# A change to a kernel

A Trainium2 kernel in Tile for eight cores. Each change is traced through the code before it is run; then its result is given, and at the end why.

## The inputs

From the reference program:

~~~python
kernel_name = 'mk_conv_seq_d2_conv_nchw64_r2_2a6a9c'
~~~

The reference program's inputs, by name, type and shape, before any split over the cores:

~~~text
x: bfloat16 [8, 32, 128, 128]
L0_conv_conv_w: bfloat16 [72, 32]
L0_conv_bn_gamma: bfloat16 [72]
L0_conv_bn_beta: bfloat16 [72]
L0_conv_bn_mean: bfloat16 [72]
L0_conv_bn_var: bfloat16 [72]
L0_conv_lamb_l: bfloat16 [32]
L0_conv_lamb_h: bfloat16 [32]
L0_conv_inside_all: bfloat16 [32, 1, 1]
L1_conv_w1: bfloat16 [32, 32, 20, 20]
~~~

## The kernel

This version passes the check below.

~~~python
import numpy as np
import ml_dtypes
from concourse import mybir, bass, libnrt
import concourse.tile as tile
dt = mybir.dt
AF = mybir.ActivationFunctionType
ALU = mybir.AluOpType
BF = dt.bfloat16
F32 = dt.float32
AX = mybir.AxisListType
KS = [[0, 1, 2, 18, 19, 0], [3, 4, 5, 15, 16, 17], [6, 7, 8, 12, 13, 14], [8, 9, 10, 10, 11, 12]]
HOME = {}
for _b in range(4):
    for _s in range(6):
        HOME.setdefault(KS[_b][_s], (_b, _s))
WCOLS = list(range(0, 33)) + list(range(95, 128))
CHUNKS = [3, 6, 6, 6, 7, 7, 7]
def input_shard_spec():
    return {"x": (("core_a", "core_b", "hbm"), None, None, None)}
def _to_rank0(arm):
    rank = arm.logical % 8
    phys = libnrt.logical_to_physical_core_id(arm.logical - rank, arm.node_id_4, trn_type="TRN2")
    mask = libnrt.get_dma_mask_from_physical(arm.pa.phys, phys)
    pa = libnrt.PhysicalAddress.from_phys(phys)
    return rank, phys, mask, pa.rid, pa.pnc
def _reflect(d):
    P = np.zeros((128, 128))
    for a in range(128):
        s = a + d
        s = -s if s < 0 else (254 - s if s > 127 else s)
        P[a, s] = 1
    return P
def _blur(n):
    g = np.exp(-0.5 * np.arange(-4, 5, dtype=np.float64) ** 2)
    g /= g.sum()
    B = np.zeros((n, n))
    for a in range(n):
        for t in range(9):
            B[a, min(max(a + t - 4, 0), n - 1)] += g[t]
    return B
def _consts():
    bf = lambda a: np.ascontiguousarray(a).astype(ml_dtypes.bfloat16)
    om = 2 * np.pi / 128
    k = np.arange(20)
    h = np.arange(128)
    al = om * np.outer(k, h + 0.5) + np.pi / 4
    be = om * np.outer(k, h + 0.5)
    A = np.stack([np.stack([np.cos(al) @ _reflect(i - 1), np.sin(al) @ _reflect(i - 1)]) for i in range(3)])
    A = A.reshape(120, 128).T
    c1 = np.zeros((2, 64, 2, 2, 120))
    for i2 in range(2):
        c1[i2, :, :, i2, :] = A.reshape(64, 2, 120)
    c1 = c1.reshape(128, 480)
    k2s = np.array(list(range(20)) + [0])
    Bm = np.stack([np.stack([(np.cos(be) @ _reflect(j - 1))[k2s], -(np.sin(be) @ _reflect(j - 1))[k2s]]) for j in range(3)])
    c2 = Bm.transpose(3, 1, 0, 2).reshape(128, 126)
    s = 2 * np.cos(om * (k[:, None] + k[None]) / 2 + np.pi / 4) * 0.5 / 16384
    cs = np.zeros((4, 32, 6, 21))
    for b in range(4):
        for sl in range(6):
            cs[b, :, sl, :] = s[KS[b][sl]][k2s]
    cs = cs.reshape(128, 126)
    maskg = np.zeros((4, 32, 8))
    for c in range(32):
        maskg[:, c, c // 4] = 1
    maskg = maskg.reshape(128, 8)
    rep = np.tile(np.eye(32), (1, 4))
    KR = np.kron(_blur(8), _blur(32)).T.reshape(2, 128, 256).transpose(1, 0, 2).reshape(128, 512)
    mask = (np.abs(np.fft.fftfreq(128)) <= 0.25) * 1.0
    G = _blur(128)
    k21 = np.arange(21)
    a21 = om * np.outer(k21, h)
    cw = (np.cos(a21) @ G.T) * mask
    sw = (np.sin(a21) @ G.T) * mask
    bw = np.zeros((20, 2, 2, 66))
    bw[:, 0, 0] = cw[:20][:, WCOLS]
    bw[:, 0, 1] = -sw[:20][:, WCOLS]
    bw[:, 1, 0] = -sw[1:21][:, WCOLS]
    bw[:, 1, 1] = -cw[1:21][:, WCOLS]
    bw = bw.reshape(20, 264)
    ch = np.cos(a21) @ G.T
    sh = np.sin(a21) @ G.T
    E = np.zeros((6, 21, 3, 2, 2, 2, 64))
    for p in range(3):
        for i2 in range(2):
            for q, t in enumerate((ch, sh)):
                E[2 * p + i2, :, p, q, :, i2, :] = t.reshape(21, 64, 2).transpose(0, 2, 1)
    E = E.reshape(126, 12 * 128)
    f32 = lambda a: np.ascontiguousarray(a).astype(np.float32)
    return dict(c1=bf(c1), c2=bf(c2), cs=f32(cs), maskg=f32(maskg), rep=bf(rep), KR=bf(KR), bw=bf(bw), E=bf(E), idn=f32(np.eye(128)))
def kernel(tc, ins, outs):
    nc = tc.nc
    out = outs[0]
    K = {n: nc.inline_tensor(a, name="cst_" + n) for n, a in _consts().items()}
    def load(pool, name, eng, dtype):
        t = pool.tile(list(K[name].shape), dtype, name="t_" + name)
        eng.dma_start(out=t[:], in_=K[name][:, :])
        return t
    with tc.sbuf_pool(name="sb", bufs=1) as sb, tc.sbuf_pool(name="wk", bufs=3) as wk:
        xt = sb.tile([128, 16, 2, 128], BF, name="xt")
        xsrc = ins["x"][:, :, :, :].flatten().rearrange("(g p f) -> p g f", p=128, f=256)
        c1 = load(sb, "c1", nc.scalar, BF)
        for q in range(4):
            eng = nc.sync if q % 2 == 0 else nc.scalar
            eng.dma_start(out=xt[:, 4 * q : 4 * q + 4].rearrange("p g r w -> p g (r w)"), in_=xsrc[:, 4 * q : 4 * q + 4])
        c2 = load(sb, "c2", nc.sync, BF)
        cwt = sb.tile([72, 32], BF, name="cwt")
        nc.sync.dma_start(out=cwt[:], in_=ins["L0_conv_conv_w"][:, :])
        bnp = sb.tile([72, 4], BF, name="bnp")
        for n, nm in enumerate(("gamma", "beta", "mean", "var")):
            nc.sync.dma_start(out=bnp[:, n : n + 1], in_=ins["L0_conv_bn_" + nm][:].rearrange("(p f) -> p f", f=1))
        lam = sb.tile([32, 3], BF, name="lam")
        nc.sync.dma_start(out=lam[:, 0:1], in_=ins["L0_conv_lamb_l"][:].rearrange("(p f) -> p f", f=1))
        nc.sync.dma_start(out=lam[:, 1:2], in_=ins["L0_conv_lamb_h"][:].rearrange("(p f) -> p f", f=1))
        nc.sync.dma_start(out=lam[:, 2:3], in_=ins["L0_conv_inside_all"][:, :, :].rearrange("c a b -> c (a b)"))
        rep = load(sb, "rep", nc.scalar, BF)
        maskg = load(sb, "maskg", nc.scalar, F32)
        idn = load(sb, "idn", nc.scalar, F32)
        csc = load(sb, "cs", nc.scalar, F32)
        W = sb.tile([128, 32, 6, 20], BF, name="W")
        w1 = ins["L1_conv_w1"][:, :, :, :]
        n = 0
        for b in range(4):
            s = 0
            while s < 6:
                e = s + 1
                while e < 6 and KS[b][e] == KS[b][e - 1] + 1:
                    e += 1
                k0 = KS[b][s]
                eng = nc.sync if n % 2 == 0 else nc.scalar
                eng.dma_start(
                    out=W[32 * b : 32 * b + 32, :, s:e, :].rearrange("p o s k -> p o (s k)"),
                    in_=w1[:, :, k0 : k0 + e - s, :].rearrange("i o s k -> i o (s k)"),
                )
                n += 1
                s = e
        KR = load(sb, "KR", nc.sync, BF)
        bw = load(sb, "bw", nc.scalar, BF)
        E = load(sb, "E", nc.sync, BF)
        S = sb.tile([128, 126, 2, 4], BF, name="S")
        nc.gpsimd.memset(S[:], 0.0)
        ones = sb.tile([128, 128], BF, name="ones")
        nc.vector.memset(ones[:], 1.0)
        ysb = []
        nimg = []
        for c, g in enumerate(CHUNKS + [0]):
            ni = 6 * g if g else 4
            y = sb.tile([128, ni // 2, 2, 128], BF, name=f"y{c}")
            nc.gpsimd.memset(y[:].rearrange("p a r w -> p (a r) w")[:, :, 32:96], 0.0)
            ysb.append(y)
            nimg.append(ni)
        T = []
        for c, ni in enumerate(nimg):
            t = sb.tile([20, ni * 21 + 1], BF, name=f"T{c}")
            nc.vector.memset(t[:], 0.0)
            T.append(t)
        U = sb.tile([128, 32, 3, 2, 20], BF, name="U")
        with tc.psum_pool(name="ps1", bufs=1) as ps:
            bnf = sb.tile([72, 4], F32, name="bnf")
            nc.vector.tensor_copy(bnf[:], bnp[:])
            sc = sb.tile([72, 2], F32, name="sc")
            nc.vector.tensor_scalar(sc[:, 0:1], bnf[:, 3:4], 1e-5, None, ALU.add)
            nc.scalar.activation(sc[:, 1:2], sc[:, 0:1], AF.Sqrt)
            nc.vector.reciprocal(sc[:, 0:1], sc[:, 1:2])
            nc.vector.tensor_tensor(sc[:, 0:1], sc[:, 0:1], bnf[:, 0:1], ALU.mult)
            cw2 = sb.tile([72, 33], F32, name="cw2")
            nc.vector.tensor_scalar(cw2[:, 0:32], cwt[:], sc[:, 0:1], None, ALU.mult)
            nc.vector.tensor_tensor(sc[:, 1:2], sc[:, 0:1], bnf[:, 2:3], ALU.mult)
            nc.vector.tensor_tensor(cw2[:, 32:33], bnf[:, 1:2], sc[:, 1:2], ALU.subtract)
            pt = ps.tile([33, 72], F32, name="pt", tag="m", bufs=2)
            nc.tensor.transpose(pt[:], cw2[:], idn[0:72, 0:72])
            cwT = sb.tile([33, 72], F32, name="cwT")
            nc.scalar.copy(cwT[:], pt[:])
            pl = ps.tile([128, 3], F32, name="pl", tag="m", bufs=2)
            nc.tensor.matmul(pl[:], rep[:], lam[:], start=True, stop=True)
            pv = sb.tile([128, 3], F32, name="pv")
            nc.scalar.copy(pv[:], pl[:])
            al = sb.tile([128, 3], F32, name="al")
            nc.vector.tensor_tensor(al[:, 1:2], pv[:, 2:3], pv[:, 0:1], ALU.mult)
            nc.vector.tensor_tensor(al[:, 0:1], al[:, 1:2], pv[:, 0:1], ALU.add)
            nc.vector.tensor_scalar(al[:, 2:3], al[:, 1:2], -1.0, None, ALU.mult)
            ma = sb.tile([128, 8], F32, name="ma")
            nc.vector.tensor_scalar(ma[:], maskg[:], al[:, 0:1], None, ALU.mult)
            prod = sb.tile([128, 9, 9], F32, name="prod")
            nc.vector.memset(prod[:], 0.0)
            nc.vector.tensor_scalar(prod[:, 4, 8:9], pv[:, 1:2], 1.0, None, ALU.add)
            pooled = sb.tile([33, 128], F32, name="pooled")
            nc.vector.memset(pooled[32:33, :], 1.0)
            for g in range(8):
                pu = ps.tile([128, 2, 240], F32, name="pu", tag="pu", bufs=3)
                for a in range(2):
                    for r in range(2):
                        nc.tensor.matmul(pu[:, a], xt[:, 2 * g + a, r, :], c1[:, 240 * r : 240 * r + 240], start=r == 0, stop=r == 1)
                dst = U[:, 4 * g : 4 * g + 4].rearrange("p a i c k -> p (a i c k)")
                if g % 2 == 0:
                    nc.vector.tensor_copy(dst, pu[:].rearrange("p a c -> p (a c)"))
                else:
                    nc.scalar.copy(dst, pu[:].rearrange("p a c -> p (a c)"))
            pm = ps.tile([32, 128], F32, name="pm", tag="m", bufs=2)
            nc.tensor.matmul(pm[:], U[:, :, 1, 0, 0], ones[:], start=True, stop=True)
            c0 = float(np.float32(np.cos(np.pi / 4)).astype(ml_dtypes.bfloat16))
            nc.scalar.activation(pooled[0:32, :], pm[:], AF.Copy, scale=1.0 / (16384.0 * c0))
            pf = ps.tile([128, 72], F32, name="pf", tag="m", bufs=2)
            nc.tensor.matmul(pf[:], pooled[:], cwT[:], start=True, stop=True)
            th = sb.tile([128, 72], F32, name="th")
            nc.scalar.activation(th[:], pf[:], AF.Tanh)
            nc.vector.tensor_tensor(
                prod[:, :, 0:8],
                th[:].rearrange("p (g t) -> p t g", g=8),
                ma[:].rearrange("p (o g) -> p o g", o=1).broadcast_to([128, 9, 8]),
                ALU.mult,
            )
            f = sb.tile([128, 9], F32, name="f")
            nc.vector.tensor_reduce(f[:], prod[:], AX.X, ALU.add)
            Z = ps.tile([128, 3, 512], F32, name="Z")
            for i in range(3):
                for b in range(4):
                    for s in range(6):
                        for c in range(2):
                            nc.tensor.matmul(
                                Z[32 * b : 32 * b + 32, i, 63 * s : 63 * s + 63],
                                U[:, :, i, c, KS[b][s]],
                                c2[:, 63 * c : 63 * c + 63],
                                start=c == 0,
                                stop=c == 1,
                            )
            def ztap(i, j):
                return Z[:, i, 0:378].rearrange("p (s j k) -> p s j k", s=6, j=3)[:, :, j, :]
            X = sb.tile([128, 6, 21], F32, name="X")
            nc.vector.tensor_scalar(X[:], ztap(0, 0), f[:, 0:1], None, ALU.mult)
            for t in range(1, 9):
                nc.vector.scalar_tensor_tensor(X[:], ztap(t // 3, t % 3), f[:, t : t + 1], X[:], ALU.mult, ALU.add)
            xdc = X[0:32, 0:6:5, 0:21:20]
            nc.vector.scalar_tensor_tensor(xdc, ztap(1, 1)[0:32, 0:6:5, 0:21:20], al[0:32, 2:3], xdc, ALU.mult, ALU.add)
            Y = sb.tile([128, 126], F32, name="Y")
            nc.vector.tensor_tensor(Y[:], X[:].rearrange("p s k -> p (s k)"), csc[:], ALU.mult)
            for b in range(4):
                sl = slice(32 * b, 32 * b + 32)
                nc.vector.tensor_tensor(S[sl, :, 0, b], Y[sl, :], Y[sl, ::-1], ALU.add)
                nc.vector.tensor_tensor(S[sl, :, 1, b], Y[sl, :], Y[sl, ::-1], ALU.subtract)
            P = ps.tile([96, 42, 8], F32, name="P", tag="m", bufs=2)
            for m in range(21):
                for s in range(6):
                    cg, hf = (s, 0) if s < 3 else (5 - s, 1)
                    nc.tensor.matmul(
                        P[32 * cg : 32 * cg + 32, 21 * hf + m, :],
                        W[:, :, s, m % 20],
                        S[:, 21 * s + m].rearrange("p a b -> p (a b)"),
                        start=True,
                        stop=True,
                    )
            Pm = sb.tile([96, 42, 4], F32, name="Pm")
            nc.scalar.copy(Pm[:], P[:, :, 4:8])
            O = sb.tile([96, 42, 4], BF, name="O")
            nc.vector.tensor_tensor(O[:], P[:, :, 0:4], Pm[:, ::-1, :], ALU.subtract)
        G = sb.tile([128, 2, 3, 42, 4], BF, name="G")
        nc.gpsimd.memset(G[:], 0.0)
        with tc.collective(replica_groups=[list(range(8))], shared_outs=[G[:]], sems=1) as cc:
            for arm in tc.SwitchCoreId([mybir.EngineType.Pool], n=256):
                rank, phys, mask, rid, pnc = _to_rank0(arm)
                b4 = 32 * (rank % 4)
                eng = [e for e in range(16) if mask >> e & 1][:6]
                cc.remote_dma_fused([
                    bass.RemoteDMATransfer(
                        dma_engine_mask=(1 << eng[2 * cg]) | (1 << eng[2 * cg + 1]),
                        srcs=[O[32 * cg : 32 * cg + 32].rearrange("p l b -> p (l b)")],
                        dsts=[bass.Dst(G[b4 : b4 + 32, rank // 4, cg].rearrange("p l b -> p (l b)"), rid=rid, pnc=pnc, write_sem=cc.sems[0].sem)],
                        alu_op=bass.HOSTGEN_ALU_COPY,
                    )
                    for cg in range(3)
                ])
                if rank == 0:
                    cc.wait_inc(cc.sems[0], 48, acquire=[G[:]])
        with tc.psum_pool(name="ps2", bufs=1) as ps:
            oflat = out[:, :, :, :].flatten().rearrange("(g p f) -> p g f", p=128, f=256)
            i0 = 0
            for c, ni in enumerate(nimg):
                for hh in range(2):
                    pT = ps.tile([20, 10, ni], F32, name="pT", tag="pT", bufs=2)
                    for kk in range(10):
                        b, s = HOME[10 * hh + kk]
                        cg, hf = (s, 0) if s < 3 else (5 - s, 1)
                        for bh in range(2):
                            nc.tensor.matmul(
                                pT[:, kk],
                                G[:, bh, cg, 21 * hf : 21 * hf + 20, b],
                                KR[:, 256 * bh + i0 : 256 * bh + i0 + ni],
                                start=bh == 0,
                                stop=bh == 1,
                            )
                    nc.vector.tensor_copy(
                        T[c][:, 0 : 21 * ni].rearrange("p (n k) -> p n k", k=21)[:, :, 1 + 10 * hh : 11 + 10 * hh],
                        pT[:].rearrange("p k n -> p n k"),
                    )
                gi = min(6, ni)
                ng = ni // gi
                V = wk.tile([126, 7, 2, 66], BF, name="V", tag="V", bufs=2)
                for g0 in range(0, ng, 3):
                    gn = min(3, ng - g0)
                    pv_ = ps.tile([126, 3, 132], F32, name="pV", tag="pV", bufs=2)
                    for g in range(gn):
                        for sh in range(2):
                            a = (g0 + g) * gi
                            nc.tensor.matmul(
                                pv_[0 : 21 * gi, g],
                                T[c][:, 21 * a + 1 - sh : 21 * (a + gi) + 1 - sh],
                                bw[:, 132 * sh : 132 * sh + 132],
                                start=sh == 0,
                                stop=sh == 1,
                            )
                    nc.scalar.copy(V[0 : 21 * gi, g0 : g0 + gn].rearrange("p g q w -> p g (q w)"), pv_[0 : 21 * gi, 0:gn])
                for p in range(gi // 2):
                    for r in range(2):
                        py = ps.tile([128, 7, 66], F32, name="py", tag="py", bufs=4)
                        for q in range(2):
                            o = ((p * 2 + q) * 2 + r) * 128
                            nc.tensor.matmul(py[:, 0:ng], E[0 : 21 * gi, o : o + 128], V[0 : 21 * gi, 0:ng, q, :], start=q == 0, stop=q == 1)
                        yv = ysb[c][:, p :: gi // 2, r, :]
                        for pc in range(2):
                            d = yv[:, :, 95 * pc : 95 * pc + 33]
                            s_ = py[:, 0:ng, 33 * pc : 33 * pc + 33]
                            if (p * 2 + r) % 2 == 0:
                                nc.vector.tensor_copy(d, s_)
                            else:
                                nc.scalar.copy(d, s_)
                    g1 = i0 // 2 + p
                    nc.sync.dma_start(
                        out=oflat[:, g1 : g1 + (ng - 1) * (gi // 2) + 1 : gi // 2, :],
                        in_=ysb[c][:, p :: gi // 2].rearrange("p g r w -> p g (r w)"),
                    )
                i0 += ni
~~~

## The check

Each version is built for the chip and then run in the instruction-level simulator with its race detector on. The run must end, and the outputs must be finite and agree with the reference within bounds. A version can fail by a data race, a semaphore race, a deadlock, NaN or inf, wrong values, a read of memory that it has not written, or a refusal by the build. The simulator fills memory that was never written with NaN and refuses most reads of bytes that still belong to an earlier tile. Tile gives a tile its slot at its first write; tiles of one tag take their slots in the order in which the code first writes them, while other ready work may be reordered; a deadlock over slots is found when the kernel is built.

## Change 1, to the kernel above

~~~diff
--- before.py
+++ after.py
@@ -65,7 +65,9 @@
         maskg[:, c, c // 4] = 1
     maskg = maskg.reshape(128, 8)
     rep = np.tile(np.eye(32), (1, 4))
-    KR = np.kron(_blur(8), _blur(32)).T.reshape(2, 128, 256).transpose(1, 0, 2).reshape(128, 512)
+    Bc = _blur(32).T
+    BcT = np.tile(np.concatenate([Bc, -Bc], 1), (3, 1))
+    KB = np.kron(_blur(8), np.eye(4)).T
     mask = (np.abs(np.fft.fftfreq(128)) <= 0.25) * 1.0
     G = _blur(128)
     k21 = np.arange(21)
@@ -80,14 +82,14 @@
     bw = bw.reshape(20, 264)
     ch = np.cos(a21) @ G.T
     sh = np.sin(a21) @ G.T
-    E = np.zeros((6, 21, 3, 2, 2, 2, 64))
-    for p in range(3):
+    E = np.zeros((4, 21, 2, 2, 2, 2, 64))
+    for p in range(2):
         for i2 in range(2):
             for q, t in enumerate((ch, sh)):
-                E[2 * p + i2, :, p, q, :, i2, :] = t.reshape(21, 64, 2).transpose(0, 2, 1)
-    E = E.reshape(126, 12 * 128)
+                E[2 * p + i2, :, p, :, q, i2, :] = t.reshape(21, 64, 2).transpose(0, 2, 1)
+    E = E.reshape(84, 8 * 128)
     f32 = lambda a: np.ascontiguousarray(a).astype(np.float32)
-    return dict(c1=bf(c1), c2=bf(c2), cs=f32(cs), maskg=f32(maskg), rep=bf(rep), KR=bf(KR), bw=bf(bw), E=bf(E), idn=f32(np.eye(128)))
+    return dict(c1=bf(c1), c2=bf(c2), cs=f32(cs), maskg=f32(maskg), rep=bf(rep), BcT=bf(BcT), KB=bf(KB), bw=bf(bw), E=bf(E), idn=f32(np.eye(128)))
 def kernel(tc, ins, outs):
     nc = tc.nc
     out = outs[0]
@@ -134,7 +136,8 @@
                 )
                 n += 1
                 s = e
-        KR = load(sb, "KR", nc.sync, BF)
+        BcT = load(sb, "BcT", nc.sync, BF)
+        KB = load(sb, "KB", nc.sync, BF)
         bw = load(sb, "bw", nc.scalar, BF)
         E = load(sb, "E", nc.sync, BF)
         S = sb.tile([128, 126, 2, 4], BF, name="S")
@@ -142,18 +145,14 @@
         ones = sb.tile([128, 128], BF, name="ones")
         nc.vector.memset(ones[:], 1.0)
         ysb = []
-        nimg = []
-        for c, g in enumerate(CHUNKS + [0]):
-            ni = 6 * g if g else 4
-            y = sb.tile([128, ni // 2, 2, 128], BF, name=f"y{c}")
-            nc.gpsimd.memset(y[:].rearrange("p a r w -> p (a r) w")[:, :, 32:96], 0.0)
+        for c in range(16):
+            y = sb.tile([128, 16, 128], BF, name=f"y{c}")
+            nc.gpsimd.memset(y[:, :, 33:95], 0.0)
             ysb.append(y)
-            nimg.append(ni)
-        T = []
-        for c, ni in enumerate(nimg):
-            t = sb.tile([20, ni * 21 + 1], BF, name=f"T{c}")
-            nc.vector.memset(t[:], 0.0)
-            T.append(t)
+        T = sb.tile([20, 32 * 21 + 1], BF, name="T")
+        nc.vector.memset(T[:], 0.0)
+        VR = sb.tile([84, 7, 1056], BF, name="VR")
+        nc.gpsimd.memset(VR[:], 0.0)
         U = sb.tile([128, 32, 3, 2, 20], BF, name="U")
         with tc.psum_pool(name="ps1", bufs=1) as ps:
             bnf = sb.tile([72, 4], F32, name="bnf")
@@ -249,83 +248,84 @@
                         start=True,
                         stop=True,
                     )
-            Pm = sb.tile([96, 42, 4], F32, name="Pm")
-            nc.scalar.copy(Pm[:], P[:, :, 4:8])
-            O = sb.tile([96, 42, 4], BF, name="O")
-            nc.vector.tensor_tensor(O[:], P[:, :, 0:4], Pm[:, ::-1, :], ALU.subtract)
-        G = sb.tile([128, 2, 3, 42, 4], BF, name="G")
-        nc.gpsimd.memset(G[:], 0.0)
-        with tc.collective(replica_groups=[list(range(8))], shared_outs=[G[:]], sems=1) as cc:
+            A = sb.tile([96, 2, 42, 4], BF, name="A")
+            nc.vector.tensor_copy(A[:, 0], P[:, :, 0:4])
+            nc.scalar.copy(A[:, 1], P[:, :, 4:8])
+            pb = ps.tile([32, 3, 168], F32, name="pb", tag="m", bufs=2)
+            for cg in range(3):
+                rows = slice(32 * cg, 32 * cg + 32)
+                nc.tensor.matmul(pb[:, cg], BcT[rows, 0:32], A[rows, 0].rearrange("p l b -> p (l b)"), start=True, stop=False)
+                nc.tensor.matmul(pb[:, cg].rearrange("p (l b) -> p l b", b=4), BcT[rows, 32:64], A[rows, 1, ::-1, :], start=False, stop=True)
+            G0 = sb.tile([32, 504], BF, name="G0")
+            pbf = pb[:].rearrange("p c l -> p (c l)")
+            nc.vector.tensor_copy(G0[:, 0:252], pbf[:, 0:252])
+            nc.scalar.copy(G0[:, 252:504], pbf[:, 252:504])
+        G1 = sb.tile([32, 504], BF, name="G1")
+        with tc.collective(replica_groups=[list(range(8))], shared_outs=[G1[:]], sems=1) as cc:
+            (recv,) = cc.sems
+            cc.remote_dma_broadcast_einops(G1[:], G0[:], remote_sem=recv, rearrange="R (S a) c -> S (R a) c")
+            cc.wait_inc(recv, 16, acquire=[G1[:]])
+        V = sb.tile([84, 8, 132], BF, name="V")
+        with tc.psum_pool(name="ps2", bufs=1) as ps:
+            for hh in range(2):
+                pT = ps.tile([20, 10, 32], F32, name="pT", tag="pT", bufs=2)
+                for kk in range(10):
+                    b, s = HOME[10 * hh + kk]
+                    cg, hf = (s, 0) if s < 3 else (5 - s, 1)
+                    o = cg * 168 + 84 * hf + b
+                    nc.tensor.matmul(pT[:, kk], G1[:, o : o + 77 : 4], KB[:], start=True, stop=True)
+                d = T[:, 0:672].rearrange("p (n k) -> p n k", k=21)[:, :, 1 + 10 * hh : 11 + 10 * hh]
+                if hh == 0:
+                    nc.vector.tensor_copy(d, pT[:].rearrange("p k n -> p n k"))
+                else:
+                    nc.scalar.copy(d, pT[:].rearrange("p k n -> p n k"))
+            for ch, (g0, gn) in enumerate(((0, 3), (3, 3), (6, 2))):
+                pV = ps.tile([84, 3, 132], F32, name="pV", tag="pV", bufs=3)
+                for g in range(gn):
+                    for sh in range(2):
+                        a = 84 * (g0 + g) + 1 - sh
+                        nc.tensor.matmul(pV[:, g], T[:, a : a + 84], bw[:, 132 * sh : 132 * sh + 132], start=sh == 0, stop=sh == 1)
+                if ch % 2 == 0:
+                    nc.vector.tensor_copy(V[:, g0 : g0 + gn], pV[:, 0:gn])
+                else:
+                    nc.scalar.copy(V[:, g0 : g0 + gn], pV[:, 0:gn])
+        with tc.collective(replica_groups=[list(range(8))], shared_outs=[VR[:]], sems=1) as cc:
             for arm in tc.SwitchCoreId([mybir.EngineType.Pool], n=256):
                 rank, phys, mask, rid, pnc = _to_rank0(arm)
-                b4 = 32 * (rank % 4)
-                eng = [e for e in range(16) if mask >> e & 1][:6]
-                cc.remote_dma_fused([
-                    bass.RemoteDMATransfer(
-                        dma_engine_mask=(1 << eng[2 * cg]) | (1 << eng[2 * cg + 1]),
-                        srcs=[O[32 * cg : 32 * cg + 32].rearrange("p l b -> p (l b)")],
-                        dsts=[bass.Dst(G[b4 : b4 + 32, rank // 4, cg].rearrange("p l b -> p (l b)"), rid=rid, pnc=pnc, write_sem=cc.sems[0].sem)],
-                        alu_op=bass.HOSTGEN_ALU_COPY,
+                if rank == 0:
+                    cc.wait_entry_barrier(synchronizes=[])
+                    cc.wait_inc(cc.sems[0], 80, acquire=[VR[:]])
+                else:
+                    cc.remote_dma_fused([
+                        bass.RemoteDMATransfer(
+                            dma_engine_mask=mask,
+                            srcs=[V[:].rearrange("p g f -> p (g f)")],
+                            dsts=[bass.Dst(VR[:, rank - 1], rid=rid, pnc=pnc, write_sem=cc.sems[0].sem)],
+                            alu_op=bass.HOSTGEN_ALU_COPY,
+                        )
+                    ])
+        with tc.psum_pool(name="ps3", bufs=1) as ps:
+            oflat = out[:, :, :, :].flatten().rearrange("(b g p f) -> p b g f", b=8, p=128, f=256)
+            n = 0
+            for rr in range(8):
+                v = V[:] if rr == 0 else VR[:, rr - 1].rearrange("p (g f) -> p g f", f=132)
+                for p in range(2):
+                    y = ysb[2 * rr + p]
+                    for g0, gn in ((0, 3), (3, 3), (6, 2)):
+                        py = ps.tile([128, 3, 2, 66], F32, name="py", tag="py", bufs=8)
+                        for r in range(2):
+                            for q in range(2):
+                                o = ((p * 2 + r) * 2 + q) * 128
+                                nc.tensor.matmul(py[:, 0:gn, r], E[:, o : o + 128], v[:, g0 : g0 + gn, 66 * q : 66 * q + 66], start=q == 0, stop=q == 1)
+                        yr = y[:, 2 * g0 : 2 * (g0 + gn), :]
+                        yr = bass.AP(yr.tensor, yr.offset, [list(yr.ap[0]), [128, 2 * gn], [95, 2], [1, 33]])
+                        src = py[:, 0:gn].rearrange("p g r (c w) -> p (g r) c w", c=2)
+                        if n % 2 == 0:
+                            nc.vector.tensor_copy(yr, src)
+                        else:
+                            nc.scalar.copy(yr, src)
+                        n += 1
+                    nc.sync.dma_start(
+                        out=oflat[:, :, 2 * rr + p, :],
+                        in_=y[:].rearrange("p (g r) w -> p g (r w)", r=2),
                     )
-                    for cg in range(3)
-                ])
-                if rank == 0:
-                    cc.wait_inc(cc.sems[0], 48, acquire=[G[:]])
-        with tc.psum_pool(name="ps2", bufs=1) as ps:
-            oflat = out[:, :, :, :].flatten().rearrange("(g p f) -> p g f", p=128, f=256)
-            i0 = 0
-            for c, ni in enumerate(nimg):
-                for hh in range(2):
-                    pT = ps.tile([20, 10, ni], F32, name="pT", tag="pT", bufs=2)
-                    for kk in range(10):
-                        b, s = HOME[10 * hh + kk]
-                        cg, hf = (s, 0) if s < 3 else (5 - s, 1)
-                        for bh in range(2):
-                            nc.tensor.matmul(
-                                pT[:, kk],
-                                G[:, bh, cg, 21 * hf : 21 * hf + 20, b],
-                                KR[:, 256 * bh + i0 : 256 * bh + i0 + ni],
-                                start=bh == 0,
-                                stop=bh == 1,
-                            )
-                    nc.vector.tensor_copy(
-                        T[c][:, 0 : 21 * ni].rearrange("p (n k) -> p n k", k=21)[:, :, 1 + 10 * hh : 11 + 10 * hh],
-                        pT[:].rearrange("p k n -> p n k"),
-                    )
-                gi = min(6, ni)
-                ng = ni // gi
-                V = wk.tile([126, 7, 2, 66], BF, name="V", tag="V", bufs=2)
-                for g0 in range(0, ng, 3):
-                    gn = min(3, ng - g0)
-                    pv_ = ps.tile([126, 3, 132], F32, name="pV", tag="pV", bufs=2)
-                    for g in range(gn):
-                        for sh in range(2):
-                            a = (g0 + g) * gi
-                            nc.tensor.matmul(
-                                pv_[0 : 21 * gi, g],
-                                T[c][:, 21 * a + 1 - sh : 21 * (a + gi) + 1 - sh],
-                                bw[:, 132 * sh : 132 * sh + 132],
-                                start=sh == 0,
-                                stop=sh == 1,
-                            )
-                    nc.scalar.copy(V[0 : 21 * gi, g0 : g0 + gn].rearrange("p g q w -> p g (q w)"), pv_[0 : 21 * gi, 0:gn])
-                for p in range(gi // 2):
-                    for r in range(2):
-                        py = ps.tile([128, 7, 66], F32, name="py", tag="py", bufs=4)
-                        for q in range(2):
-                            o = ((p * 2 + q) * 2 + r) * 128
-                            nc.tensor.matmul(py[:, 0:ng], E[0 : 21 * gi, o : o + 128], V[0 : 21 * gi, 0:ng, q, :], start=q == 0, stop=q == 1)
-                        yv = ysb[c][:, p :: gi // 2, r, :]
-                        for pc in range(2):
-                            d = yv[:, :, 95 * pc : 95 * pc + 33]
-                            s_ = py[:, 0:ng, 33 * pc : 33 * pc + 33]
-                            if (p * 2 + r) % 2 == 0:
-                                nc.vector.tensor_copy(d, s_)
-                            else:
-                                nc.scalar.copy(d, s_)
-                    g1 = i0 // 2 + p
-                    nc.sync.dma_start(
-                        out=oflat[:, g1 : g1 + (ng - 1) * (gi // 2) + 1 : gi // 2, :],
-                        in_=ysb[c][:, p :: gi // 2].rearrange("p g r w -> p g (r w)"),
-                    )
-                i0 += ni
~~~

### Trace

1. The hunks in order.
- Constants: `KR` goes. `BcT` [96,64] (blur(32).T beside its negative, tiled 3 times) and `KB` [32,32] arrive. `E` becomes [84,1024] with r before q.
- Loads: `BcT` and `KB` on `nc.sync`.
- Buffers: 16 tiles `y` [128,16,128], one `T` [20,673], and `VR` [84,7,1056].
- End of ps1: `A` [96,2,42,4], `pb` [32,3,168] on tag "m", then `G0` [32,504].
- First collective: broadcast from `G0` into `G1`, wait 16.
- ps2: one pass of `pT` and `pV` into `V` [84,8,132].
- Second collective: ranks 1 to 7 send `V` to `VR`, wait 80.
- ps3: `py` [128,3,2,66] with 8 buffers, copies through a hand-built AP, and 16 stores.

2. Constants. `BcT` is np.tile of [32,64] by (3,1), so rows 32cg to 32cg+31 each hold the same block. As lhsT, `BcT[rows,0:32]` is B.T, so the product is B @ A0, and columns 32:64 give -B @ A1. The old kernel formed `P[:, :, 0:4] - Pm[:, ::-1, :]` and later applied kron(blur8, blur32). The blur over channels now comes first and the batch blur follows as kron(blur8, eye4). Mathematically these are the same.

3. Space. The `y` tiles take 16*4096 = 65536 bytes per partition and `VR` takes 7*1056*2 = 14784. `xt` takes 8192, `W` 7680, `U` 7680, `E` 2048 and `S` 2016. The rest is small, far below about 208 KiB. In PSUM, ps1 holds "m" 2 + "pu" 3 + `Z` 3 = 8 banks. `pb` is 504*4 = 2016 bytes, one bank. ps2 holds 2+3 banks. ps3 holds 8 banks of 1584 bytes each. All fit.

4. Slots of tag "m". The order is pt, pl, pm, pf, P, pb. `pb` takes the slot of `pf`, whose reader is the Tanh activation, long before. `P` stays live in the other slot until the two copies into `A`. No cycle appears.

5. `A` and operand legality. `A[:, 0]` comes from `P[:, :, 0:4]` on VectorE and `A[:, 1]` from `P[:, :, 4:8]` on ScalarE. Both read one bank, and Tile serializes two engines on one bank. The moving operand `A[rows, 1, ::-1, :]` covers 42 x 4 = 168 columns with a negative middle step, and its output view is also 42 x 4. Both operands start at partition 32*cg, which is 0, 32 or 64, so the bases agree.

6. The accumulation bits in `pb`. Each cg issues start=True, then start=False on the same 168 columns. The start of cg=1 clears bits over the whole bank, but by then group 0 has had both its matmuls. Data of group 0 stays. Matmuls run in program order, so flags alone give no error.

7. Is it safe for the three cg to write one bank? Run the loop:
- cg=0: K=32 at partitions 0 to 31, row tile 0, output partitions 0:32, bytes 0 to 671.
- cg=1: K=32 at 32 to 63, row tile 32, output partitions 0:32, bytes 672 to 1343.
- cg=2: K=32 at 64 to 95, row tile 64, output partitions 0:32, bytes 1344 to 2015.

All six matmuls write the same bank and the same quadrant. The Trainium skill's page "PSUM — Partial Sum Buffer" says that different row tiles may not access the same bank at the same time, that software must synchronize them, and that such writes into one bank and quadrant raise the collision error. Disjoint columns do not help.

8. Does anything order them? The second matmul of cg=0 uses row group 0 and the first of cg=1 uses row group 1. The skill's page "TensorE: Matmul & The Clock Gate" says matmuls in distinct row groups run concurrently, starting about 4 ns apart. Each streams 168 columns, so they overlap by most of their length. Both sit on the TensorE queue, where Tile adds queue order only, which is not enough across row tiles. `pb` is one tile, and no instruction of another engine stands between the cg trips: the first reader is `nc.vector.tensor_copy(G0[:, 0:252], ...)`, after all six. Nothing closes this.

9. Did the old code have the same form? `P` used K=128 `W` operands, writing different column groups, and `Z` used K=128 `U`. `pf` has K=33 and `pt` K=72, each starting at 0 as a lone matmul. So no earlier bank took writes from two row tiles; `pb` is new in this.

10. First collective. `R (S a) c -> S (R a) c` with R=8, S=8, a=4 gives each rank 32 rows, (source rank, channel in four). `KB` on those rows blurs over the source rank, so image n = 4b + a. `G1` is entirely covered, and is read after `wait_inc(recv, 16, acquire=[G1[:]])`. How the broadcast splits its increments is not printed.

11. ps2 indices. `o = cg*168 + 84*hf + b` and step 4 give 20 columns; the largest is 336+84+2+76 = 498, inside 504. `T` slices: g=0, sh=0 is 1:85; g=7, sh=0 is 589:673, and `T` has 673 columns. Slot 0 of each 21 stays zero from the memset, as before. `V` is written for g 0 to 7 in full. `pV` groups each start and end within one row tile, K=20 at partition 0.

12. Second collective. Seven senders write `VR[:, 0]` to `VR[:, 6]`, disjoint slices. The wait of 80 equals the sum of the mask sizes only if those sum to 80, for example three of 16 and four of 8; `libnrt` tables are not printed. `VR` is memset before the collective, and the entry barrier stands between that and remote writes as far as the names show. No finding is made.

13. ps3. `E` at o = ((p*2+r)*2+q)*128 matches its p, r, q layout; the last is 7*128 = 896, ending at 1024. `py[:, 0:gn, r]` closes r=0 before r=1 starts, and both use K=84 at partition 0, one row position. The AP [128,2gn],[95,2],[1,33] writes 0:33 and 95:128, and the memset writes 33:95, so all of `y` is written. `oflat` has 8*16*128*256 elements, the output's size, and index 2rr+p puts channels 4rr+2p and the next in place.

14. Weighing. Arithmetic, shapes and space hold. The unprinted semaphore counts (16, 80) stay possible but unproved. The first fault met is the `pb` loop: matmuls from row tiles 0, 32 and 64 into one bank and quadrant with queue order alone. This arises on every schedule that keeps the code's order. The forecast is a PSUM bank conflict, reported as a data race.

Verdict before the run: it fails with a data race (chance of passing: 23 in 100).

### Result

The version failed with a data race.

~~~text
concourse.bass_interp.WorkerRaceCondition: Worker process crashed during simulation: 1 (exit code 1), 2 (exit code 1), 3 (exit code 1), 4 (exit code 1), 5 (exit code 1), 6 (exit code 1), 7 (exit code 1), 8 (exit code 1)
Worker 1 raised bass_rust.PsumBankConflict: PSUM bank conflict (core 0): PE WRITE(pb_574) and the earlier PE WRITE(pb_574) both use PSUM bank 1, partitions 0-31, and nothing orders them: the earlier instruction is PE instruction #614 and engine PE is only synchronized with PE instructions through #610. PSUM collision: two Tensor Engine matmuls from different row tiles (stationary operands at SBUF partitions 0 and 32, tiling mode 32x32) write the same PSUM bank quadrant (partitions 0-31 and 0-31) without ordering. The PE array runs different row tiles of one tiling mode concurrently; on trn2 th [cut]
Prior Instruction I-576 :  PE Matmult wait:S[Activation_88]>=10 out=[dt.float32@pb_574_set:[[504, 32], [1, 168]]] in=[dt.bfloat16@A_571_set+332:[[336, 32], [-4, 42], [1, 4]], dt.bfloat16@t_BcT_138_set+32:[[64, 32], [1, 32]]] start_tensor_calc=False stop_tensor_calc=True tile_size=(32, 32) tile_position=(0, 0) ldweights=False  layer=timed_kernel
Current Instruction I-577 :  PE Matmult out=[dt.float32@pb_574_set+168:[[504, 32], [1, 168]]] in=[dt.bfloat16@A_571_set+10752:[[336, 32], [1, 168]], dt.bfloat16@t_BcT_138_set+2048:[[64, 32], [1, 32]]] start_tensor_calc=True stop_tensor_calc=False tile_size=(32, 32) tile_position=(32, 0) ldweights=False  layer=timed_kernel
Prior Instruction Traceback:
File "kernel.py", line 258, in kernel
nc.tensor.matmul(pb[:, cg].rearrange("p (l b) -> p l b", b=4), BcT[rows, 32:64], A[rows, 1, ::-1, :], start=False, stop=True)
~~~

## Trying a fix

Steps 7 and 8 found it: I-576 is the `stop=True` matmul of cg=0 at tile_position (0, 0), I-577 the `start=True` matmul of cg=1 at (32, 0), both in bank 1. Each cg needs its own bank; tag "pu" offers three.

~~~diff
--- before.py
+++ after.py
@@ -252,13 +252,14 @@
             nc.vector.tensor_copy(A[:, 0], P[:, :, 0:4])
             nc.scalar.copy(A[:, 1], P[:, :, 4:8])
-            pb = ps.tile([32, 3, 168], F32, name="pb", tag="m", bufs=2)
+            G0 = sb.tile([32, 504], BF, name="G0")
             for cg in range(3):
                 rows = slice(32 * cg, 32 * cg + 32)
-                nc.tensor.matmul(pb[:, cg], BcT[rows, 0:32], A[rows, 0].rearrange("p l b -> p (l b)"), start=True, stop=False)
-                nc.tensor.matmul(pb[:, cg].rearrange("p (l b) -> p l b", b=4), BcT[rows, 32:64], A[rows, 1, ::-1, :], start=False, stop=True)
-            G0 = sb.tile([32, 504], BF, name="G0")
-            pbf = pb[:].rearrange("p c l -> p (c l)")
-            nc.vector.tensor_copy(G0[:, 0:252], pbf[:, 0:252])
-            nc.scalar.copy(G0[:, 252:504], pbf[:, 252:504])
+                pb = ps.tile([32, 168], F32, name="pb", tag="pu", bufs=3)
+                nc.tensor.matmul(pb[:], BcT[rows, 0:32], A[rows, 0].rearrange("p l b -> p (l b)"), start=True, stop=False)
+                nc.tensor.matmul(pb[:].rearrange("p (l b) -> p l b", b=4), BcT[rows, 32:64], A[rows, 1, ::-1, :], start=False, stop=True)
+                if cg % 2 == 0:
+                    nc.vector.tensor_copy(G0[:, 168 * cg : 168 * cg + 168], pb[:])
+                else:
+                    nc.scalar.copy(G0[:, 168 * cg : 168 * cg + 168], pb[:])
         G1 = sb.tile([32, 504], BF, name="G1")
         with tc.collective(replica_groups=[list(range(8))], shared_outs=[G1[:]], sems=1) as cc:
~~~

Three `pb` tiles take the three "pu" slots, whose `pu` readers finished before `Z` could be formed, so each row tile writes a bank of its own. The total stays at 8 banks. The three copies of 168 columns fill all 504 of `G0` in the old order. No slot cycle appears. What remains open lies behind this fault: the count of 80, the entry barrier with `synchronizes=[]`, and rounding in `A` and `G0`. These cost some confidence. Chance of passing: 80 in 100.

The patched version passed the check.

The run confirms that one bank per `cg` ends the conflict, and no second fault appeared; the patched version was not run on a chip. The patch cures the fault, keeps the change whole and adds no ordering between the row tiles. "Each cg needs its own bank" is too strong: operands in one row tile could share a bank. `pT`, `pV` and `py` already keep to partition 0, so no other place needs mending.

## Why change 1 failed

The deciding rule is on the Trainium skill's PSUM page: different row tiles must not access one bank at the same time, disjoint columns included. Before the change the channel blur was part of `KR`, applied with K=128 operands, so no two row tiles met in a bank.

A chip would be harmed too: the PSUM page reports error 1004 for such writes from 4 fp32 columns per matmul upward, and here each has 168.

The trace in hindsight. The forecast was right, and by the true cause. Steps 7 and 8 decided it, and they hold. Step 12 rested on unprinted mask sizes for the count of 80, and step 10 on an unprinted increment split for 16. The latter is settled: a `rearrange=` push adds 2 per sender, and 8 senders make 16. The patched version keeps both waits, so its pass clears both in the simulator; on a chip they were not run.

To carry over. When a change slices stationary and moving operands so that matmuls fall in different row tiles, as here at partitions 32i with K=32, check whether matmuls of different row tiles of one tiling mode write the same PSUM bank and quadrant with no synchronization between them; disjoint columns and TensorE queue order do not separate them.
